# A change to a kernel

A Trainium2 kernel in raw Bass. Each change is traced through the code before it is run; then its result is given, and at the end why.

## The inputs

From the reference program:

~~~python
kernel_name = 'mk_macaron_d1_jaxref_r4_582f08'
_drawn_inputs = setup_inputs
def setup_inputs(seed: int=0):
    np.random.seed(seed)
    _w = jnp.asarray
    def _L0_attn_setup():
        import jax, jax.numpy as jnp
        import numpy as np
        B, S, HID = (2, 512, 256)
        H, DH = (16, 64)
        RAMP = 32
        NEG = -1000000000.0
        def _split_heads(x):
            b, s, _ = x.shape
            return x.reshape(b, s, H, DH).transpose(0, 2, 1, 3)
        key = jax.random.key(seed)
        ks = jax.random.split(key, 6)
        sc = 1.0 / np.sqrt(HID)
        return {'query': jax.random.normal(ks[0], (B, S, HID), dtype=jnp.float32), 'Wq': jax.random.normal(ks[1], (HID, H * DH), dtype=jnp.float32) * sc, 'Wk': jax.random.normal(ks[2], (HID, H * DH), dtype=jnp.float32) * sc, 'Wv': jax.random.normal(ks[3], (HID, H * DH), dtype=jnp.float32) * sc, 'Wo': jax.random.normal(ks[4], (H * DH, HID), dtype=jnp.float32) * sc, 'span_val': jax.random.uniform(ks[5], (1, H, 1, 1), dtype=jnp.float32, minval=0.0, maxval=0.2)}
    _L0_attn_in = _L0_attn_setup()
    def _L0_ffn_setup():
        import jax, jax.numpy as jnp
        import numpy as np
        BLOCK = 16
        _GRID = jnp.array([0.0, 0.5, 1.0, 1.5, 2.0, 3.0, 4.0, 6.0], dtype=jnp.float32)
        _MID = jnp.array([0.25, 0.75, 1.25, 1.75, 2.5, 3.5, 5.0], dtype=jnp.float32)
        def fp4_quant_dequant(x):
            shape = x.shape
            xb = x.reshape(shape[:-1] + (shape[-1] // BLOCK, BLOCK))
            scale = jnp.max(jnp.abs(xb), axis=-1, keepdims=True) / 6.0
            scale = jnp.maximum(scale, jnp.float32(1e-12))
            xn = xb / scale
            idx = jnp.searchsorted(_MID, jnp.abs(xn))
            q = _GRID[idx] * jnp.sign(xn) * scale
            return q.reshape(shape)
        def fp4_linear(x, w):
            xq = fp4_quant_dequant(x)
            wq = fp4_quant_dequant(w)
            return jnp.einsum('bsk,nk->bsn', xq, wq)
        key = jax.random.key(seed)
        k1, k2, k3, k4 = jax.random.split(key, 4)
        H, I = (256, 704)
        x = jax.random.normal(k1, (4, 1024, H), dtype=jnp.float32)
        w_gate = jax.random.normal(k2, (I, H), dtype=jnp.float32) * 0.02
        w_up = jax.random.normal(k3, (I, H), dtype=jnp.float32) * 0.02
        w_down = jax.random.normal(k4, (H, I), dtype=jnp.float32) * 0.02
        return {'x': x, 'w_gate': w_gate, 'w_up': w_up, 'w_down': w_down}
    _L0_ffn_in = _L0_ffn_setup()
    _d = {'L0_attn_query': _L0_attn_in['query'], 'L0_attn_Wq': _L0_attn_in['Wq'], 'L0_attn_Wk': _L0_attn_in['Wk'], 'L0_attn_Wv': _L0_attn_in['Wv'], 'L0_attn_Wo': _L0_attn_in['Wo'], 'L0_attn_span_val': _L0_attn_in['span_val'], 'L0_ffn_w_gate': _L0_ffn_in['w_gate'], 'L0_ffn_w_up': _L0_ffn_in['w_up'], 'L0_ffn_w_down': _L0_ffn_in['w_down']}
    _x0 = _d['L0_attn_query']
    _d['L0_attn_query'] = jax.random.normal(jax.random.fold_in(jax.random.key(seed), 1), (8, 1024, 256), dtype=_x0.dtype)
    del _x0
    return _d
def setup_inputs(seed=0):
    import zlib
    import numpy as np
    out = dict(_drawn_inputs(seed))
    spreads = {}
    factors = {'L0_attn_span_val': 24.762}
    for name, (base, spread) in spreads.items():
        noise = np.random.default_rng([zlib.crc32(name.encode()), seed]).standard_normal(out[name].shape)
        drawn = base * np.exp(spread * noise) if base else spread * noise
        out[name] = jnp.asarray(drawn.astype(out[name].dtype))
    for name, factor in factors.items():
        out[name] = (out[name] * factor).astype(out[name].dtype)
    return out
~~~

## The kernel

This version passes the check below. Parts that the changes do not touch are left out, as marked.

~~~python
from contextlib import ExitStack
import concourse.bass as bass
from concourse import mybir
F32 = mybir.dt.float32
F32R = mybir.dt.float32r
BF16 = mybir.dt.bfloat16
F16 = mybir.dt.float16
I32 = mybir.dt.int32
ALU = mybir.AluOpType
ACT = mybir.ActivationFunctionType
AX = mybir.AxisListType
P = 128
BATCH, SEQ, HID = 8, 1024, 256
HEADS, DH = 16, 64
INNER = 704
TOKENS = BATCH * SEQ
QB = 16
# ... lines 18 to 20 left out
HALF_I = INNER // 2
XB, HB = HID // QB, INNER // QB
MACROS = TOKENS // (2 * P)
UNROLL = 4
# ... lines 25 to 32 left out
QT = SEQ // P
# ... lines 34 to 49 left out
def ffn_weights(nc, ctx, args, wgt):
    sb = lambda name, shape, dt=F32: ctx.enter_context(nc.sbuf_tensor("prep_" + name, shape, dt))
    sem = Sems(nc, ctx, "prep")
# ... lines 53 to 56 left out
    amax, scale, tied, recip = (sb(n, [P, wide // QB]) for n in ("amax", "scale", "tied", "recip"))
    ident = sb("ident", [P, P])
    ps = ctx.enter_context(nc.psum_tensor("prep_ps", [P, 4, 1024], F32))
# ... lines 60 to 117 left out
    def on_tensor(pe):
        pe.wait_ge(sem("ident"), 1)
        for i, (g, k) in enumerate(groups):
# ... lines 121 to 123 left out
            for t in range(IT):
                at = t * HID + k * P if g < 2 else k * IPAD + t * P
                last = nc.tensor.transpose(ps[:, i % 4, t * P:(t + 1) * P], wq[g][:, at:at + P], ident[:])
            last.then_inc(sem("turned"), 1)
# ... lines 128 to 131 left out
            act.wait_ge(sem("turned"), i + 1)
# ... lines 133 to 136 left out
WIDE = 2 * INNER + 2 * HID
XCOL = 2 * INNER
NB = WIDE // QB
def ffn_pass(nc, tag, src, dst, dram, wgt, reload):
    with ExitStack() as ctx:
        sb = lambda name, shape, dt=F32: ctx.enter_context(nc.sbuf_tensor(f"{tag}_{name}", shape, dt))
        sem = Sems(nc, ctx, tag)
# ... lines 144 to 152 left out
        unit = sb("unit", [P, WIDE])
# ... lines 154 to 157 left out
        scale = sb("scale", [P, 2, NB])
# ... lines 159 to 165 left out
        gu_ps = ctx.enter_context(nc.psum_tensor(f"{tag}_gu_ps", [P, 4, 512], F32))
        xT_ps = ctx.enter_context(nc.psum_tensor(f"{tag}_xT_ps", [P, 512], F32))
        hT_ps = ctx.enter_context(nc.psum_tensor(f"{tag}_hT_ps", [P, 1024], F32))
        down_ps = ctx.enter_context(nc.psum_tensor(f"{tag}_down_ps", [P, 512], F32))
# ... lines 170 to 173 left out
        rows = lambda dram_ap, m: dram_ap.rearrange("(m p j) k -> m p (j k)", p=P, j=2)[m]
# ... lines 175 to 191 left out
        def _(sp):
# ... lines 193 to 209 left out
            def body(i, k, r):
# ... lines 211 to 213 left out
                done = i - 2 * UNROLL + 1
# ... lines 215 to 225 left out
        def _(dve):
# ... lines 227 to 241 left out
                    dve.wait_ge(sem("unit"), m)
# ... lines 243 to 249 left out
                    dve.wait_ge(sem("unit"), m + AHEAD_X)
# ... lines 251 to 266 left out
                nc.vector.tensor_scalar(scale[:, par, blk], amax[:, blk], SIXTH, MIN_SCALE, ALU.mult, ALU.max).then_inc(sem("scale"), 1)
# ... lines 268 to 271 left out
                                        ALU.mult).then_inc(sem("unit"), 1)
# ... lines 273 to 284 left out
            def residual(m, k, turn):
                dve.wait_ge(sem("down_done"), 2 * m + 2)
                dve.wait_ge(sem(f"res_loaded{k}"), turn * 16 + 16)
                if has(m - UNROLL):
                    dve.wait_ge(sem(f"stored{k}"), turn * 16)
                nc.vector.scalar_tensor_tensor(out=x_out[:, k, :], in0=down_ps[:], scalar=0.5, in1=x_res[:, k, :],
                                               op0=ALU.mult, op1=ALU.add).then_inc(sem("residual_done"), 1)
# ... lines 292 to 310 left out
        def _(pool):
# ... lines 312 to 319 left out
            def scale_rows(m, par):
                pool.wait_ge(sem("code"), m + 1)
                pool.wait_ge(sem("scale"), m + 1)
                if has(m - 1):
                    pool.wait_ge(sem("x_turned"), m)
                nc.gpsimd.tensor_tensor(blocks_of(x_q[:]), blocks_of(code[:, XCOL:]), per_block(scale[:, par, XCOL // QB:], 2 * XB),
                                        ALU.mult).then_inc(sem("x_q"), 1)
            def scale_inner(m, j, par):
                pool.wait_ge(sem("code"), m + AHEAD_X + 1)
                pool.wait_ge(sem("scale"), m + AHEAD_X + 1)
                if has(m - 2):
                    pool.wait_ge(sem("h_turned"), 2 * m + j - 3)
                nc.gpsimd.tensor_tensor(blocks_of(h_q[:, par, j, :INNER]), blocks_of(code[:, j * INNER:(j + 1) * INNER]),
                                        per_block(scale[:, par, j * HB:(j + 1) * HB], HB), ALU.mult).then_inc(sem("h_q"), 1)
# ... lines 334 to 343 left out
        def _(act):
            act.wait_ge(sem("ident"), 1)
            nc.scalar.activation(minus[:], ident[:], ACT.Copy, scale=-1.0).then_inc(sem("minus"), 1)
            def coarsen(i):
                a, b = set_cols(i)
                act.wait_ge(sem("unit"), i + AHEAD_X + 1)
                nc.scalar.activation(coarse[:, a:b], unit[:, a:b], ACT.Abs, scale=2.0 ** 22).then_inc(sem("coarse"), 1)
            def out_rows(m, part, par):
# ... lines 352 to 354 left out
                nc.scalar.activation(xT[part][:, par].rearrange("p k n -> p (k n)"), xT_ps[:], ACT.Copy).then_inc(sem(("xT_hi", "xT_lo")[part]), 1)
            def out_inner(m, j, part):
# ... lines 357 to 360 left out
                nc.scalar.activation(hT[part][:, j].rearrange("p k n -> p (k n)"), hT_ps[:, :IPAD], ACT.Copy).then_inc(sem(("hT_hi", "hT_lo")[part]), 1)
# ... lines 362 to 386 left out
        def _(pe):
            def turn(out, data, first, last):
                return nc.tensor.matmul(out, data, ident[:], start=first, stop=last, is_transpose=True, skip_group_check=True)
            def turn_rows(m):
# ... lines 391 to 393 left out
                for n, (kt, j) in enumerate((kt, j) for kt in range(KT) for j in range(2)):
                    last = turn(xT_ps[:, n * P:(n + 1) * P], x_q[:, j * HID + kt * P:j * HID + (kt + 1) * P], n == 0, False)
                last.then_inc(sem("x_turned"), 1)
# ... lines 397 to 400 left out
            def turn_inner(m, j, par):
# ... lines 402 to 404 left out
                for kt in range(IT):
                    last = turn(hT_ps[:, kt * P:(kt + 1) * P], h_q[:, par, j, kt * P:(kt + 1) * P], kt % 4 == 0, False)
                last.then_inc(sem("h_turned"), 1)
            def rest_inner(m, j):
                pe.wait_ge(sem("hT_hi"), 2 * m + j + 1)
                for a, b in ((0, 4), (4, IT)):
                    last = nc.tensor.matmul(hT_ps[:, a * P:b * P], minus[:], hT[0][:, j, a:b].rearrange("p k n -> p (k n)"),
                                            start=False, stop=True, skip_group_check=True)
                last.then_inc(sem("h_rest"), 1)
            def product(m, j, par, half):
                passes = [(kt, a, b) for kt in range(KT) for a, b in ((0, 0), (0, 1), (1, 0))]
                for n, (kt, a, b) in enumerate(passes):
                    for c in (2 * half, 2 * half + 1):
                        last = nc.tensor.matmul(gu_ps[:, c, 0:HALF_I], xT[a][:, par, kt, j * P:(j + 1) * P],
                                                gu[b][:, kt, c * HALF_I:(c + 1) * HALF_I],
                                                start=n == 0, stop=n == len(passes) - 1)
                last.then_inc(sem(("gate_done", "up_done")[half]), 1)
# ... lines 422 to 431 left out
            def down_product(m, j):
# ... lines 433 to 436 left out
                for n, (kt, a, b) in enumerate(passes):
                    last = nc.tensor.matmul(down_ps[:, j * HID:(j + 1) * HID], hT[a][:, j, kt, :], down[b][:, kt, :],
                                            start=n == 0, stop=n == len(passes) - 1)
                last.then_inc(sem("down_done"), 1)
# ... lines 441 to 472 left out
SUM_EPS = 1e-8
PSCALE = 2.0 ** 14
VCOLS = 2 * (DH + 1)
VPART = (VCOLS, DH + 1)
CHUNK = 512
# ... lines 478 to 492 stand in the diff
        return [(0, 0, max(w, 2 * P))]
    first = CHUNK if w - CHUNK >= 2 * P else w - 2 * P
    return [(CHUNK - first, 0, first), (CHUNK, first, w - first)]
def starts_rows(b, r):
    return isinstance(r, int) and r == 0 and not (isinstance(b, int) and b == BATCH - 1)
def pair_steps(before, after, fresh, values, rows=False):
    q, k, v, turn_o, wo, turn_x = ([(kind, c, dg) for c in range(n)] for kind, n, dg in (
        ("q", 2, 1), ("k", 2, 1), ("v", 4, 1), ("o_turn", 2, -1), ("wo", 4, -1), ("x_turn", 4, 1)))
    pieces = q + k if after else [None] * 4
    if fresh:
        pieces = turn_x + q + k + v
    if not fresh:
        pieces += v[:2] if values and after else [None] * 2
# ... lines 506 to 563 stand in the diff
    sem = Sems(nc, ctx, "pa")
    names = ("wq", "wk", "wv", "wo")
    raw = [sb("raw_" + n, [P, 2048]) for n in names]
    parts = [[sb(f"{n}_{part}", [P, 2048], F32R) for part in ("hi", "lo")] for n in ("even", "odd")]
    big = sb("big", [P, 1])
    biggest = sb("biggest", [P, 1])
    expo = sb("expo", [P, 1])
    flip = sb("flip", [P, 1])
    unscale = sb("unscale", [P, 1])
    span = sb("span", [P, HEADS])
    index = sb("index", [P, QT], I32)
    place = sb("place", [P, QT])
    mask = sb("mask", [P, QT, HEADS])
    def load(sp):
        for i, n in enumerate(names):
# ... lines 579 to 581 left out
    def store(sp):
        for order, i in enumerate((2, 0, 1, 3)):
            sp.wait_ge(sem("lo"), order + 1)
# ... lines 585 to 604 left out
    def on_pool(pool):
        nc.gpsimd.iota(index[:], [[P, QT]], base=0, channel_multiplier=1).then_inc(sem("index"), 1)
        pool.wait_ge(sem("big"), 1)
        nc.gpsimd.partition_all_reduce(biggest[:], big[:], P, bass.bass_isa.ReduceOp.max).then_inc(sem("biggest"), 1)
        for order, i in enumerate((2, 0, 1, 3)):
# ... lines 610 to 612 left out
            hi, lo = parts[order % 2]
            nc.gpsimd.tensor_tensor(lo[:], raw[i][:], hi[:].bitcast(F32), ALU.subtract).then_inc(sem("lo"), 1)
    def on_scalar(act, first):
        for order, i in list(enumerate((2, 0, 1, 3)))[2 * first:2 * first + 2]:
# ... lines 617 to 623 left out
            nc.scalar.activation(parts[order % 2][0][:], raw[i][:], ACT.Copy).then_inc(sem("hi"), 1)
    def on_vector(dve):
# ... lines 626 to 633 left out
        dve.wait_ge(sem("index"), 1)
# ... lines 635 to 648 left out
        nc.vector.tensor_scalar(raw[3][:], raw[3][:], unscale[:, 0:1], None, ALU.mult).then_inc(sem("o_scaled"), 1)
        nc.vector.tensor_scalar(raw[2][:], raw[2][:], flip[:, 0:1], None, ALU.mult).then_inc(sem("v_scaled"), 1)
    return load, store, stored, on_pool, on_vector, on_scalar
def prepare(nc, args, dram, wgt, keep):
    with ExitStack() as ctx:
# ... lines 654 to 657 left out
        def _(sp):
# ... lines 659 to 663 left out
        def _(pool):
# ... lines 665 to 667 left out
        def _(dve):
            f_vector(dve, a_vector)
        @block.tensor
        def _(pe):
            f_tensor(pe)
        @block.scalar
        def _(act):
            f_scalar(act, a_scalar)
def attention(nc, src, dst, dram, keep):
    with ExitStack() as ctx:
        sb = lambda name, shape, dt=F32: ctx.enter_context(nc.sbuf_tensor("at_" + name, shape, dt))
        pb = lambda name, shape, dt=F32: ctx.enter_context(nc.psum_tensor("at_" + name, shape, dt))
        sem = Sems(nc, ctx, "at")
# ... lines 681 to 689 left out
        xT = [sb(f"xT_{part}", [P, KT, SEQ], F32R) for part in ("hi", "lo")]
        side = {n: [sb(f"{n}_{part}", [P, SEQ], F32R) for part in ("hi", "lo")] for n in "qk"}
        q_st, kh_st, kl_st = ([[sb(f"{n}{i}{a}", [P, SEQ], F32R) for a in range(2)] for i in range(2)] for n in ("q_st", "kh_st", "kl_st"))
        v_masked = sb("v_masked", [P, QT, 4, DH])
        twin_mask = sb("twin_mask", [P, QT, 4])
        v_cols = [sb(f"v_cols{i}", [P, QT, 2, VCOLS], F16) for i in range(2)]
        neg_max = sb("neg_max", [P, 4])
# ... lines 697 to 702 stand in the diff
        o_norm = sb("o_norm", [P, QT, 2, DH])
        oT = [sb(f"oT_{part}", [P, QT, P], F32R) for part in ("hi", "lo")]
        ident, ident_b, causal = sb("ident", [P, P]), sb("ident_b", [P, P], BF16), sb("causal", [P, P], BF16)
        s_ps = [pb(f"s_ps{i}", [P, 2 * CHUNK]) for i in range(2)]
        t_ps = [pb(f"t_ps{i}", [P, CHUNK]) for i in range(2)]
        o_ps = pb("o_ps", [P, CHUNK])
        side_ps = pb("side_ps", [P, CHUNK])
        start_ps = [side_ps, t_ps[0], t_ps[1], o_ps]
        block = ctx.enter_context(nc.Block())
        seq_rows = lambda ap, b: ap.rearrange("(b j p) k -> b p j k", b=BATCH, p=P)[b]
        def over_pairs(eng, start, pair, end):
            def sequence(b, first, last):
                pair(b, 0, 0, not first, True, False, 1)
# ... lines 716 to 718 left out
                pair(b, PAIRS - 1, 1, True, not last, not last, None)
# ... lines 720 to 726 left out
        def _(sp):
# ... lines 728 to 734 left out
            def place(g, par):
# ... lines 736 to 740 left out
                                         side[n][part][a * DH:(a + 1) * DH, :].bitcast(F32)).then_inc(sem(f"{n}_placed{par}"), 16)
            def start():
                load_x(0)
                load_qk(0, 0)
                load_v(0)
# ... lines 746 to 751 stand in the diff
                sp.dma_start(acc[:], seq_rows(src, b)).then_inc(sem("acc_loaded"), 16)
            def store_acc(b, count):
                sp.wait_ge(sem("wo_added"), count * (4 * PAIRS) + AHEAD["wo_added"])
# ... lines 755 to 760 stand in the diff
                if after:
# ... lines 762 to 767 stand in the diff
                sp.wait_ge(sem("wo_added"), g * 4 - 4 + AHEAD["wo_added"])
                sp.dma_start(w_out[par][:].rearrange("p s n -> p (s n)").bitcast(F32),
                             dram["wo"][r].rearrange("p s n -> p (s n)")).then_inc(sem(f"w_out{par}"), 16)
                if isinstance(r, int) and r == 0 and before:
                    store_acc(b - 1, b)
# ... lines 773 to 780 left out
        def _(pool):
# ... lines 782 to 791 left out
            pool.sem_inc(sem("v_cols"), AHEAD["v_cols"])
            def root(n):
                pool.wait_ge(sem("var_eps"), n)
                nc.gpsimd.tensor_tensor(rstd[:], var_eps[:], power[:], ALU.pow).then_inc(sem("rstd"), 1)
            def masks(g, r):
                if g is not None:
                    pool.wait_ge(sem("v_masked"), g * 2)
                    pool.sem_inc(sem("passed_pool"), 1)
# ... lines 800 to 806 stand in the diff
                for c in range(2):
                    pool.wait_ge(sem("v_masked"), 2 * g + (2 * c + 2 - 2 * par))
                    pool.sem_inc(sem("passed_pool"), 1)
                    rows = slice(c * (QT // 2), (c + 1) * (QT // 2))
                    vm = v_masked[:, rows, 2 * par:2 * par + 2, :]
                    nc.gpsimd.tensor_copy(vc[:, rows, :, 0:DH], vm).then_inc(sem("v_hi"), 1)
                    pool.wait_ge(sem("v_hi"), 2 * g + (c + 1))
                    nc.gpsimd.tensor_tensor(vc[:, rows, :, DH + 1:2 * DH + 1], vm, vc[:, rows, :, 0:DH], ALU.subtract).then_inc(sem("v_cols"), 1)
            def outputs(g):
                pool.wait_ge(sem("o_copied"), g * NU + (NU + AHEAD["o_copied"]))
                nc.gpsimd.tensor_tensor(o_sum[:], o_raw[:, :, :DH + 1], o_raw[:, :, DH + 1:], ALU.add).then_inc(sem("o_sum"), 1)
                pool.wait_ge(sem("rden"), g + 1)
                nc.gpsimd.tensor_tensor(o_norm[:].rearrange("p j a d -> p a j d"), o_sum[:, :, :DH].rearrange("p (a j) d -> p a j d", a=2),
                                        rden[:].rearrange("p (a j) -> p a j", a=2).unsqueeze(3).broadcast_to([P, 2, QT, DH]),
                                        ALU.mult).then_inc(sem("o_norm"), 1)
# ... lines 822 to 825 left out
            def pair(b, r, par, before, after, fresh, twin):
                g = b * PAIRS + r
                if after and par == 1:
                    masks(g + 1, 0 if fresh else r + 1)
                if before:
                    outputs(g - 1)
                if after:
# ... lines 833 to 835 left out
            pool.sem_inc(sem("o_sum"), AHEAD["o_sum"])
            over_pairs(pool, start, pair, lambda: outputs(BATCH * PAIRS - 1))
        @block.tensor
        def _(pe):
# ... lines 840 to 842 left out
            def project(w, c, g, par, bank):
                wts = w_qk[par]
                passes = [(kt, s, t) for kt in range(KT) for s, t in ((0, 0), (0, 1), (1, 0))]
                for i, (kt, s, t) in enumerate(passes):
                    last = nc.tensor.matmul(bank[:], wts[:, w, s, kt, :], xT[t][:, kt, c * CHUNK:(c + 1) * CHUNK],
                                            start=i == 0, stop=i == len(passes) - 1)
                last.then_inc(sem(("q_done", "k_done")[w]), 1)
            def project_values(c, g, bank):
# ... lines 851 to 853 left out
                for half in range(2):
                    tokens = slice((2 * c + half) * P, (2 * c + half + 1) * P)
                    for i, (kt, s, t) in enumerate(passes):
                        last = nc.tensor.matmul(bank[:, half * 2 * P:(half + 1) * 2 * P], xT[t][:, kt, tokens], w_v[:, s, kt, :],
                                                start=i == 0, stop=i == len(passes) - 1)
                last.then_inc(sem("v_done"), 1)
            def piece(kind, c, g, gp, par, par_p, prev, bank=side_ps):
# ... lines 861 to 869 left out
                if kind == "x_turn":
                    if c == 0:
                        pe.wait_ge(sem("xn"), g + QT)
                    for i in range(GROUP):
                        last = nc.tensor.transpose(bank[:, i * P:(i + 1) * P],
                                                   xn[:, (c % 2) * GROUP + i, (c // 2) * P:(c // 2 + 1) * P], ident[:])
                    last.then_inc(sem("x_turned"), 1)
                    return "xT_lo", gp + (c + 1)
                if kind == "o_turn":
                    if c == 0:
                        pe.wait_ge(sem("o_norm"), gp + 1)
                    for i in range(GROUP):
                        last = nc.tensor.transpose(side_ps[:, i * P:(i + 1) * P],
                                                   o_norm[:, c * GROUP + i].rearrange("p a d -> p (a d)"), ident[:])
                    last.then_inc(sem("o_turned"), 1)
# ... lines 885 to 888 left out
                for jj in range(2):
                    passes = ((0, 0), (0, 1), (1, 0))
                    for i, (s, t) in enumerate(passes):
                        last = nc.tensor.matmul(side_ps[:, jj * HID:(jj + 1) * HID], oT[s][:, 2 * c + jj, :], w_out[par_p][:, t, :],
                                                start=i == 0, stop=i == 2)
                last.then_inc(sem("wo_done"), 1)
# ... lines 895 to 897 left out
            def scores(n, g, par):
                a, j = UNITS[n]
# ... lines 900 to 902 left out
                pe.wait_ge(sem("exp_done"), g * NU + (n - 1 + AHEAD["exp_done"]))
                chunks = score_chunks(j)
                for ci, (col, k0, w) in enumerate(chunks):
# ... lines 906 to 908 left out
                    nc.tensor.matmul(out, qs, kh_st[par][a][:, k0:k0 + w], start=True, stop=False)
                    last = nc.tensor.matmul(out, qs, kl_st[par][a][:, k0:k0 + w], start=False, stop=not lastc)
                    if lastc:
                        diag = col + j * P - k0
                        last = nc.tensor.matmul(s_ps[n % 2][:, diag:diag + P], ident_b[:], causal[:], start=False, stop=True)
                last.then_inc(sem("scores_done"), 1)
            def turn(i, g):
                n, k0, count = GROUPS[i]
                if k0 == 0:
                    pe.wait_ge(sem("exp_done"), g * NU + (n + 1 + AHEAD["exp_done"]))
                pe.wait_ge(sem("eT_lo"), g * NG + (i - 1 + AHEAD["eT_lo"]))
                for b in range(count):
                    last = nc.tensor.transpose(t_ps[i % 2][:, b * P:(b + 1) * P], e_rows[:, n % 4, (k0 + b) * P:(k0 + b + 1) * P], ident[:])
                last.then_inc(sem("turned"), 1)
            def value(i, g, par):
                n, k0, count = GROUPS[i]
                a, j = UNITS[n]
                pe.wait_ge(sem("eT_lo"), g * NG + (i + 1 + AHEAD["eT_lo"]))
# ... lines 927 to 937 stand in the diff
                for n, (kind, c) in enumerate(START_PIECES):
                    if n == 4:
                        pe.wait_ge(sem("xT_lo"), 4)
                    out.append(piece(kind, c, 0, 0, 0, 1, out[n - 4] if n >= 4 else ("consts", 3), start_ps[n % 4]))
                scores(0, 0, 0)
                scores(1, 0, 0)
            def pair(b, r, par, before, after, fresh, twin):
                g = b * PAIRS + r
                pe.wait_ge(sem("wo_added"), g * 4 - 4 + AHEAD["wo_added"])
                pe.wait_ge(sem("v_masked"), g * 2 + (2 if par else 4))
                prev = ("k_lo", 2 * g + 2)
                for kind, i, dg in pair_steps(before, after, fresh, par == 1, starts_rows(b, r)):
                    if kind == "scores":
                        scores(i, g + dg, par ^ dg)
                    elif kind == "turn":
# ... lines 953 to 958 stand in the diff
                        prev = piece(kind, i, g + 1, g - 1, 1 - par, 1 - par, prev)
            def end():
                g = BATCH * PAIRS - 1
                prev = ("wo_added", 4 * g + AHEAD["wo_added"])
                for kind, c in OUT_PIECES:
                    prev = piece(kind, c, None, g, 0, 1, prev)
            pe.sem_inc(sem("value_done"), AHEAD["value_done"])
            pe.sem_inc(sem("turned"), AHEAD["turned"])
# ... lines 967 to 969 left out
        def _(act):
            def copy_side(out, done, count, signal, scale=1.0, bank=side_ps):
                act.wait_ge(sem(done), count)
                nc.scalar.activation(out, bank[:], ACT.Copy, scale=scale).then_inc(sem(signal), 1)
            def piece(kind, c, g, gp, bank=side_ps):
# ... lines 975 to 977 left out
                elif kind == "o_turn":
                    act.wait_ge(sem("wo_added"), 4 * gp + AHEAD["wo_added"])
                    copy_side(oT[0][:, c * GROUP:(c + 1) * GROUP].rearrange("p j n -> p (j n)"), "o_turned", 2 * gp + (c + 1), "oT_hi")
                elif kind == "x_turn":
                    copy_side(xT[0][:, c // 2, (c % 2) * CHUNK:(c % 2 + 1) * CHUNK], "x_turned", g + (c + 1), "xT_hi", 1.0, bank)
            def exp(n, g, par):
                a, j = UNITS[n]
# ... lines 985 to 1014 stand in the diff
                        copy_out(i, g + dg)
                    elif kind == "x_turn_hi":
                        piece("x_turn", i, b * 4 + 4, None)
                    elif kind.endswith("_hi"):
                        piece(kind[:-3], i, g + 1, g - 1)
            def end():
                for kind, c in OUT_PIECES:
                    piece(kind, c, None, BATCH * PAIRS - 1)
            act.sem_inc(sem("exp_done"), AHEAD["exp_done"])
            act.sem_inc(sem("o_copied"), AHEAD["o_copied"])
            over_pairs(act, start, pair, end)
        @block.vector
        def _(dve):
            def split_side(out, hi, ready, count, signal, scale=1.0, bank=side_ps):
                dve.wait_ge(sem(ready), count)
                nc.vector.scalar_tensor_tensor(out=out, in0=bank[:], scalar=scale, in1=hi.bitcast(F32),
                                               op0=ALU.mult, op1=ALU.subtract).then_inc(sem(signal), 1)
            def piece(kind, c, g, gp, bank=side_ps):
                cols = slice(c * CHUNK, (c + 1) * CHUNK)
                if kind in ("q", "k"):
                    hi, lo = side[kind]
                    split_side(lo[:, cols], hi[:, cols], f"{kind}_hi", 2 * g + (c + 1), f"{kind}_lo", 1.0 / DH if kind == "q" else 1.0, bank)
                elif kind == "v":
                    dve.wait_ge(sem("v_done"), 2 * g + (c + 1))
                    dve.wait_ge(sem("twin_mask"), g + 2)
                    dve.wait_ge(sem("v_cols"), 2 * g + AHEAD["v_cols"])
                    tiles = slice(2 * c, 2 * c + 2)
                    nc.vector.tensor_tensor(v_masked[:, tiles].rearrange("p t a d -> p (t a) d"), bank[:].rearrange("p (r d) -> p r d", d=DH),
                                            twin_mask[:, tiles].rearrange("p t a -> p (t a)").unsqueeze(2).broadcast_to([P, 8, DH]),
                                            ALU.mult).then_inc(sem("v_masked"), 1)
                elif kind == "o_turn":
                    o = [oT[s][:, c * GROUP:(c + 1) * GROUP].rearrange("p j n -> p (j n)") for s in range(2)]
                    split_side(o[1], o[0], "oT_hi", 2 * gp + (c + 1), "oT_lo")
                elif kind == "x_turn":
                    out = [xT[s][:, c // 2, (c % 2) * CHUNK:(c % 2 + 1) * CHUNK] for s in range(2)]
                    split_side(out[1], out[0], "xT_hi", g + (c + 1), "xT_lo", 1.0, bank)
                elif kind == "wo":
                    dve.wait_ge(sem("wo_done"), 4 * gp + (c + 1))
                    rows = acc[:, 2 * c:2 * c + 2, :].rearrange("p j k -> p (j k)")
                    nc.vector.tensor_tensor(rows, side_ps[:], rows, ALU.add).then_inc(sem("wo_added"), 1)
            def row_max(n, g):
                a, j = UNITS[n]
                col = score_chunks(j)[0][0]
                dve.wait_ge(sem("scores_done"), g * NU + (n + 1))
                nc.vector.tensor_reduce(neg_max[:, n % 4:n % 4 + 1], s_ps[n % 2][:, col:col + P * (j + 1)], AX.X, ALU.max,
                                        negate=True).then_inc(sem("max_done"), 1)
            def turn_lo(i, g):
                n, k0, count = GROUPS[i]
# ... lines 1063 to 1068 stand in the diff
                    nc.vector.scalar_tensor_tensor(out=den[:], in0=e_sum[:, par, :], scalar=SUM_EPS * PSCALE, in1=o_sum[:, :, DH],
                                                   op0=ALU.mult, op1=ALU.add).then_inc(sem("den"), 1)
                else:
                    dve.wait_ge(sem("den"), g + 1)
                    nc.vector.reciprocal(rden[:], den[:]).then_inc(sem("rden"), 1)
            def norm_x(n, step):
# ... lines 1075 to 1078 left out
                elif step == QT:
                    dve.wait_ge(sem("stats"), n * QT)
                    dve.sem_inc(sem("passed"), 1)
# ... lines 1082 to 1085 left out
                elif step <= QT + QT // 2:
                    if step == QT + 1:
                        dve.wait_ge(sem("rstd"), n)
                    for j in range(2 * (step - QT - 1), 2 * (step - QT)):
                        nc.vector.tensor_scalar(xn[:, j, :], x[:, j, :], moments[:, j, 0:1], rstd[:, j:j + 1],
                                                ALU.subtract, ALU.mult).then_inc(sem("xn"), 1)
            def start():
                for step in range(QT + QT // 2 + 1):
                    norm_x(1, step)
                for n, (kind, c) in enumerate(START_PIECES):
# ... lines 1096 to 1101 stand in the diff
                    if kind == "norm_x":
                        norm_x(b + 2, i)
                    elif kind == "max":
# ... lines 1105 to 1110 stand in the diff
                        piece("x_turn", i, b * 4 + 4, None)
                    elif kind.endswith("_lo"):
                        if kind == "wo_lo" and i == 0:
                            dve.wait_ge(sem("acc_loaded"), b * 16 + (0 if isinstance(r, int) and r == 0 else 16))
                        piece(kind[:-3], i, g + 1, g - 1)
            def end():
                for step in range(2):
                    normalise(step, BATCH * PAIRS - 1, 1)
                for kind, c in OUT_PIECES:
                    piece(kind, c, None, BATCH * PAIRS - 1)
            nc.vector.memset(power[:], -0.5).then_inc(sem("power"), 1)
            for name in ("eT_lo", "wo_added"):
                dve.sem_inc(sem(name), AHEAD[name])
            over_pairs(dve, start, pair, end)
def macaron(nc, args, out, phases=("ffn1", "attn", "ffn2")):
    dram = {
        "gu": [nc.dram_tensor(f"gu_{part}", (P, KT, 2 * INNER), F32, kind="Internal").ap() for part in ("hi", "lo")],
        "down": [nc.dram_tensor(f"down_{part}", (P, IT, HID), F32, kind="Internal").ap() for part in ("hi", "lo")],
# ... lines 1129 to 1132 left out
    rows = [nc.dram_tensor(f"rows{i}", (TOKENS, HID), F32, kind="Internal").ap() for i in range(2)]
    x = args["x"].rearrange("b s k -> (b s) k")
    y = out.rearrange("b s k -> (b s) k")
    with ExitStack() as ctx:
        keep = {
            "mask": ctx.enter_context(nc.sbuf_tensor("keep_mask", [P, QT, HEADS], F32)),
            "mask_hi": ctx.enter_context(nc.sbuf_tensor("keep_mask_hi", [P, QT, HEADS], F16)),
# ... lines 1140 to 1142 left out
        for n, phase in enumerate(phases):
# ... lines 1144 to 1146 left out
            else:
                with ExitStack() as weights:
                    wgt = {
                        "gu": [weights.enter_context(nc.sbuf_tensor(f"{phase}_w_gu_{part}", [P, KT, 2 * INNER], F32R)) for part in ("hi", "lo")],
                        "down": [weights.enter_context(nc.sbuf_tensor(f"{phase}_w_down_{part}", [P, IT, HID], F32R)) for part in ("hi", "lo")],
# ... lines 1152 to 1173 left out
~~~

## The check

Each version is built for the chip and then run in the instruction-level simulator with its race detector on. The run must end, and the outputs must be finite and agree with the reference within bounds. A version can fail by a data race, a semaphore race, a deadlock, NaN or inf, wrong values, a read of memory that it has not written, or a refusal by the build. The simulator fills memory that was never written with NaN and refuses most reads of bytes that still belong to an earlier tile. The race detector takes semaphore waits and drains, with what follows from them, as order. Queue order serves between TensorE's matmuls and transposes, except in the row-tile case below; on another engine it does not order a compute instruction's write after an earlier compute instruction's read, whatever the distance. It also counts as data races, when nothing orders them, two engines on one PSUM bank and 32-partition quadrant, reads included; two matmuls from different row tiles of one tiling mode into one bank and quadrant; and two Pool instructions in which different Q7 cores both read or both write the same 16 partitions, the cores being counted from each operand's start partition. A wait on an engine's compute instruction covers its earlier compute instructions. Most reads of SBUF or PSUM bytes last written under another tensor's name are refused, padding included.

## Change 1, to the kernel above

~~~diff
--- before.py
+++ after.py
@@ -478,15 +478,27 @@
 GROUP = CHUNK // P
 ORDER = (7, 0, 5, 1, 6, 3, 4, 2)
 UNITS = [(a, j) for a in range(2) for j in ORDER]
-GROUPS = [(n, k0, min(GROUP, j + 1 - k0)) for n, (a, j) in enumerate(UNITS) for k0 in range(0, j + 1, GROUP)]
-NORM = (7, 8)
+FLIPPED = (7,)
+FLIPS = [n for n, (a, j) in enumerate(UNITS) if j in FLIPPED]
+FLIP_AFTER = {n + 2: n for n in FLIPS}
+GROUPS = [(n, k0, min(GROUP, j + 1 - k0)) for n, (a, j) in enumerate(UNITS) if j not in FLIPPED for k0 in range(0, j + 1, GROUP)]
+NORM = (6, 7)
 ROWS_FROM = 8
-SLOTS = (0, 2, 4, 6, 8, 10, 11, 13, 15, 17, 19, 20, 21, 22)
-FRESH_SLOTS = (0, 1, 3, 4, 5, 7, 8, 10, 11, 12, 14, 15, 16, 18, 20, 21, 22, 23)
+SLOTS = (0, 1, 3, 5, 7, 9, 10, 11, 13, 15, 17, 18, 19, 20)
+FRESH_SLOTS = (0, 1, 2, 3, 4, 6, 7, 8, 10, 11, 12, 13, 14, 16, 18, 19, 20, 21)
 NU, NG = len(UNITS), len(GROUPS)
 LAST_GROUP = {n: i for i, (n, _, _) in enumerate(GROUPS)}
 LAG = 3
 EBUF = 6
+VALUES, COPIED = [], []
+for group, (unit, _, _) in enumerate(GROUPS):
+    VALUES.append(("group", group))
+    if LAST_GROUP[unit] == group:
+        COPIED.append(unit)
+        if unit in FLIP_AFTER:
+            VALUES.append(("flip", FLIP_AFTER[unit]))
+            COPIED.append(FLIP_AFTER[unit])
+NV = len(VALUES)
 def score_chunks(j):
     w = P * (j + 1)
     if w <= CHUNK:
@@ -506,58 +518,68 @@
     pieces += turn_o + wo if before else [None] * 6
     if not fresh:
         pieces += v[2:] if values and after else [None] * 2
-    slots = {i: [] for i in range(NG)}
+    slots = {i: [] for i in range(NG + len(FLIPS))}
     for i, piece in zip(FRESH_SLOTS if fresh else SLOTS, pieces, strict=True):
         slots[i].append(piece)
     steps, late_hi, late_lo = [], [], []
     def flush(late):
         steps.extend(late)
         late.clear()
+    def values_of(i, dg):
+        steps.append(("value", i, dg))
+        m = GROUPS[i][0]
+        if LAST_GROUP[m] == i:
+            steps.append(("copy", m, dg))
+            if m in FLIP_AFTER:
+                steps.append(("value_flip", FLIP_AFTER[m], dg))
+                steps.append(("copy", FLIP_AFTER[m], dg))
+    place = -1
     for n in range(NU):
         more = n + 2 < NU or after
         unit = ((n + 2) % NU, (n + 2) // NU)
+        soon = ((n + 1) % NU, (n + 1) // NU)
         if more:
             steps.append(("scores",) + unit)
-        for i in [i for i, (m, _, _) in enumerate(GROUPS) if m == n]:
-            first = GROUPS[i][1] == 0
+        for first, i in enumerate([i for i, (m, _, _) in enumerate(GROUPS) if m == n] or [None]):
+            place += 1
             flush(late_hi)
-            steps.append(("turn", i, 0))
-            if i or before:
-                steps.append(("lo", (i - 1) % NG, (i - 1) // NG))
+            if i is not None:
+                steps.append(("turn", i, 0))
+                if i or before:
+                    steps.append(("lo", (i - 1) % NG, (i - 1) // NG))
             flush(late_lo)
-            if first and more:
+            if not first and more:
                 steps.append(("max",) + unit)
-            if i >= LAG or before:
-                steps.append(("value", (i - LAG) % NG, (i - LAG) // NG))
-                m = GROUPS[(i - LAG) % NG][0]
-                if LAST_GROUP[m] == (i - LAG) % NG:
-                    steps.append(("copy", m, (i - LAG) // NG))
-            if before and i in NORM:
-                steps.append(("norm", NORM.index(i), -1))
-            if rows and i >= ROWS_FROM:
-                steps.append(("norm_x", i - ROWS_FROM, 1))
-            for piece in slots[i]:
+            if i is not None and (i >= LAG or before):
+                values_of((i - LAG) % NG, (i - LAG) // NG)
+            if before and place in NORM:
+                steps.append(("norm", NORM.index(place), -1))
+            if rows and place >= ROWS_FROM:
+                steps.append(("norm_x", place - ROWS_FROM, 1))
+            for piece in slots[place]:
                 flush(late_hi)
                 flush(late_lo)
                 if piece:
                     steps.append(piece)
                     late_hi.append((piece[0] + "_hi",) + piece[1:])
                     late_lo.append((piece[0] + "_lo",) + piece[1:])
+        if soon[0] in FLIPS and (soon[1] == 0 or after):
+            steps.append(("flat_lo",) + soon)
         if more:
             steps.append(("exp",) + unit)
+            if unit[0] in FLIPS:
+                steps.append(("flat_hi",) + unit)
     flush(late_hi)
     flush(late_lo)
     if not after:
         steps.append(("lo", NG - 1, 0))
         for i in range(NG - LAG, NG):
-            steps.append(("value", i, 0))
-            if LAST_GROUP[GROUPS[i][0]] == i:
-                steps.append(("copy", GROUPS[i][0], 0))
+            values_of(i, 0)
     return steps
 START_PIECES = [("x_turn", c) for c in range(4)] + [("q", 0), ("q", 1), ("k", 0), ("k", 1)] + [("v", c) for c in range(4)]
 OUT_PIECES = [("o_turn", 0), ("o_turn", 1), ("wo", 0), ("wo", 1), ("wo", 2), ("wo", 3)]
 PIECES = ("x_turn", "q", "k", "v", "o_turn", "wo")
-AHEAD = {"exp_done": 2, "eT_lo": 2, "value_done": NG + 1, "o_copied": 1, "wo_added": 5, "v_cols": 2, "turned": NG,
+AHEAD = {"exp_done": 2, "eT_lo": 2, "value_done": NV + 1, "o_copied": 1, "wo_added": 5, "v_cols": 2, "turned": NG,
          "o_sum": 1}
 def attention_weights(nc, ctx, args, dram, keep):
     sb = lambda name, shape, dt=F32: ctx.enter_context(nc.sbuf_tensor("pa_" + name, shape, dt))
@@ -697,6 +719,8 @@
         e_rows = sb("e_rows", [P, 4, SEQ])
         e_sum = sb("e_sum", [P, 2, NU])
         eT = [sb(f"eT_{part}", [P, EBUF, CHUNK], F16) for part in ("hi", "lo")]
+        e_flat = [sb(f"e_flat{f}", [P, 2, P * (UNITS[n][1] + 1)], F16) for f, n in enumerate(FLIPS)]
+        eT_flip = [sb(f"eT_flip{f}", [P, 2 * (UNITS[n][1] + 1), P], F16) for f, n in enumerate(FLIPS)]
         o_raw = sb("o_raw", [P, NU, VCOLS])
         o_sum = sb("o_sum", [P, NU, DH + 1])
         den, rden = (sb(n, [P, NU]) for n in ("den", "rden"))
@@ -746,6 +770,12 @@
                 load_qk(1, 1)
                 load_acc(0)
                 place(0, 0)
+            def flip(f, g):
+                sp.wait_ge(sem("flat_lo"), g * len(FLIPS) + f + 1)
+                sp.sem_inc(sem("passed_sp"), 1)
+                sp.wait_ge(sem("value_done"), g * NV + (VALUES.index(("flip", FLIPS[f])) + 1 - NV + AHEAD["value_done"]))
+                sp.sem_inc(sem("passed_sp"), 1)
+                sp.dma_start_transpose(eT_flip[f][:], e_flat[f][:].rearrange("p s k -> p (s k)")).then_inc(sem(f"flipped{f}"), 16)
             def load_x(b):
                 sp.dma_start(x[:], seq_rows(src, b)).then_inc(sem("x_loaded"), 16)
             def load_acc(b):
@@ -755,6 +785,7 @@
                 sp.dma_start(seq_rows(dst, b), acc[:]).then_inc(sem("stored"), 16)
             def pair(b, r, par, before, after, fresh, twin):
                 g = b * PAIRS + r
+                flip(0, g)
                 if isinstance(r, int) and r == 0 and not (isinstance(b, int) and b == BATCH - 1):
                     sp.wait_ge(sem("xn"), b * QT + QT)
                     load_x(b + 1)
@@ -762,6 +793,7 @@
                     sp.wait_ge(sem("k_done"), g * 2 + 2)
                     load_qk(r + 2, par)
                     place(g + 1, 1 - par)
+                flip(1, g)
                 if par == 0:
                     sp.wait_ge(sem("v_masked"), g * 2 + 4)
                     load_v(twin)
@@ -800,7 +832,7 @@
                 nc.gpsimd.tensor_copy(twin_mask[:], keep["mask"][:, :, bass.ds(r * 2, 4)]).then_inc(sem("twin_mask"), 2)
             def values(g, r, par):
                 vc = v_cols[par]
-                pool.wait_ge(sem("value_done"), g * NG - NG + AHEAD["value_done"])
+                pool.wait_ge(sem("value_done"), g * NV - NV + AHEAD["value_done"])
                 pool.sem_inc(sem("passed_pool"), 1)
                 nc.gpsimd.tensor_copy(vc[:, :, :, DH], keep["mask_hi"][:, :, bass.ds(r * 2, 2)]).then_inc(sem("v_edge"), 1)
                 nc.gpsimd.tensor_copy(vc[:, :, :, 2 * DH + 1], keep["mask_lo"][:, :, bass.ds(r * 2, 2)]).then_inc(sem("v_edge"), 1)
@@ -927,11 +959,21 @@
                 if i == 0:
                     pe.wait_ge(sem("v_cols"), 2 * g + (2 + AHEAD["v_cols"]))
                 if k0 == 0:
-                    pe.wait_ge(sem("o_copied"), g * NU + (n + AHEAD["o_copied"]))
+                    pe.wait_ge(sem("o_copied"), g * NU + (COPIED.index(n) + AHEAD["o_copied"]))
                 for b in range(count):
                     for s in range(2):
                         last = nc.tensor.matmul(o_ps[:, :VPART[s]], eT[s][:, i % EBUF, b * P:(b + 1) * P], v_cols[par][:, k0 + b, a, :VPART[s]],
                                                 start=k0 + b == 0 and s == 0, stop=k0 + b == j and s == 1)
+                last.then_inc(sem("value_done"), 1)
+            def value_flip(n, g, par):
+                a, j = UNITS[n]
+                f = FLIPS.index(n)
+                pe.wait_ge(sem(f"flipped{f}"), g * 16 + 16)
+                pe.wait_ge(sem("o_copied"), g * NU + (COPIED.index(n) + AHEAD["o_copied"]))
+                for b in range(j + 1):
+                    for s in range(2):
+                        last = nc.tensor.matmul(o_ps[:, :VPART[s]], eT_flip[f][:, s * (j + 1) + b, :], v_cols[par][:, b, a, :VPART[s]],
+                                                start=b == 0 and s == 0, stop=b == j and s == 1)
                 last.then_inc(sem("value_done"), 1)
             def start():
                 out = []
@@ -953,6 +995,8 @@
                         turn(i, g)
                     elif kind == "value":
                         value(i, g + dg, par ^ (dg & 1))
+                    elif kind == "value_flip":
+                        value_flip(i, g + dg, par ^ (dg & 1))
                     elif kind == "x_turn":
                         prev = piece(kind, i, b * QT + QT, b * 4 + 4, 1 - par, 1 - par, prev)
                     elif kind in PIECES:
@@ -985,30 +1029,45 @@
                 col = score_chunks(j)[0][0]
                 w = P * (j + 1)
                 act.wait_ge(sem("max_done"), g * NU + (n + 1))
-                act.wait_ge(sem("turned"), g * NG + (LAST_GROUP[(n - 4) % NU] + 1 + (n - 4) // NU * NG + AHEAD["turned"]))
+                if (n - 4) % NU in FLIPS:
+                    act.wait_ge(sem("flat_lo"), g * len(FLIPS) + (FLIPS.index((n - 4) % NU) + 1 + (n - 4) // NU * len(FLIPS)))
+                else:
+                    act.wait_ge(sem("turned"), g * NG + (LAST_GROUP[(n - 4) % NU] + 1 + (n - 4) // NU * NG + AHEAD["turned"]))
                 nc.scalar.activation(e_rows[:, n % 4, :w], s_ps[n % 2][:, col:col + w], ACT.Exp, bias=neg_max[:, n % 4:n % 4 + 1],
                                      accum_out=e_sum[:, par, a * QT + j:a * QT + j + 1]).then_inc(sem("exp_done"), 1)
+            def flat_hi(n, g):
+                f = FLIPS.index(n)
+                w = P * (UNITS[n][1] + 1)
+                act.wait_ge(sem("exp_done"), g * NU + (n + 1 + AHEAD["exp_done"]))
+                if not (isinstance(g, int) and g == 0):
+                    act.wait_ge(sem(f"flipped{f}"), g * 16)
+                nc.scalar.activation(e_flat[f][:, 0, :], e_rows[:, n % 4, :w], ACT.Copy, scale=PSCALE).then_inc(sem("flat_hi"), 1)
             def turn_hi(i, g):
                 n, k0, count = GROUPS[i]
                 act.wait_ge(sem("turned"), g * NG + (i + 1 + AHEAD["turned"]))
-                act.wait_ge(sem("value_done"), g * NG + (i - EBUF + 1 + AHEAD["value_done"]))
+                read = VALUES.index(("group", (i - EBUF) % NG)) + 1 + (i - EBUF) // NG * NV
+                act.wait_ge(sem("value_done"), g * NV + (read + AHEAD["value_done"]))
                 nc.scalar.activation(eT[0][:, i % EBUF, :count * P], t_ps[i % 2][:, :count * P], ACT.Copy, scale=PSCALE).then_inc(sem("eT_hi"), 1)
             def copy_out(n, g):
                 a, j = UNITS[n]
-                act.wait_ge(sem("value_done"), g * NG + (LAST_GROUP[n] + 1 + AHEAD["value_done"]))
-                if n == 0:
+                done = VALUES.index(("flip", n) if n in FLIPS else ("group", LAST_GROUP[n])) + 1
+                act.wait_ge(sem("value_done"), g * NV + (done + AHEAD["value_done"]))
+                if n == COPIED[0]:
                     act.wait_ge(sem("o_sum"), g + AHEAD["o_sum"])
                 nc.scalar.activation(o_raw[:, a * QT + j, :], o_ps[:, :VCOLS], ACT.Copy).then_inc(sem("o_copied"), 1)
             def start():
                 for n, (kind, c) in enumerate(START_PIECES):
                     piece(kind, c, 0, None, start_ps[n % 4])
                 exp(0, 0, 0)
+                flat_hi(0, 0)
                 exp(1, 0, 0)
             def pair(b, r, par, before, after, fresh, twin):
                 g = b * PAIRS + r
                 for kind, i, dg in pair_steps(before, after, fresh, par == 1, starts_rows(b, r)):
                     if kind == "exp":
                         exp(i, g + dg, par ^ dg)
+                    elif kind == "flat_hi":
+                        flat_hi(i, g + dg)
                     elif kind == "turn":
                         turn_hi(i, g)
                     elif kind == "copy":
@@ -1063,6 +1122,12 @@
                 dve.wait_ge(sem("eT_hi"), g * NG + (i + 1))
                 nc.vector.scalar_tensor_tensor(out=eT[1][:, i % EBUF, :count * P], in0=t_ps[i % 2][:, :count * P], scalar=PSCALE,
                                                in1=eT[0][:, i % EBUF, :count * P], op0=ALU.mult, op1=ALU.subtract).then_inc(sem("eT_lo"), 1)
+            def flat_lo(n, g):
+                f = FLIPS.index(n)
+                w = P * (UNITS[n][1] + 1)
+                dve.wait_ge(sem("flat_hi"), g * len(FLIPS) + f + 1)
+                nc.vector.scalar_tensor_tensor(out=e_flat[f][:, 1, :], in0=e_rows[:, n % 4, :w], scalar=PSCALE, in1=e_flat[f][:, 0, :],
+                                               op0=ALU.mult, op1=ALU.subtract).then_inc(sem("flat_lo"), 1)
             def normalise(step, g, par):
                 if step == 0:
                     dve.wait_ge(sem("o_sum"), g + (1 + AHEAD["o_sum"]))
@@ -1096,6 +1161,7 @@
                     piece(kind, c, 0, None, start_ps[n % 4])
                 row_max(0, 0)
                 row_max(1, 0)
+                flat_lo(0, 0)
             def pair(b, r, par, before, after, fresh, twin):
                 g = b * PAIRS + r
                 for kind, i, dg in pair_steps(before, after, fresh, par == 1, starts_rows(b, r)):
@@ -1105,6 +1171,8 @@
                         row_max(i, g + dg)
                     elif kind == "lo":
                         turn_lo(i, g + dg)
+                    elif kind == "flat_lo":
+                        flat_lo(i, g + dg)
                     elif kind == "norm":
                         normalise(i, g - 1, 1 - par)
                     elif kind == "x_turn_lo":
~~~

### Trace

1. Hunks in order.
 - Constants: `FLIPPED`, `FLIPS`, `FLIP_AFTER`, a shorter `GROUPS`, new `NORM`, `SLOTS` and `FRESH_SLOTS`, and `VALUES`, `COPIED`, `NV`. `LAG = 3` and `EBUF = 6` stay.
 - `pair_steps`: slots indexed by `place`; new steps `value_flip`, `flat_lo`, `flat_hi`.
 - `AHEAD["value_done"]` becomes `NV + 1`.
 - SBUF: `e_flat0/1`, `eT_flip0/1`, fp16.
 - SP: `flip` with `dma_start_transpose`, semaphores `flipped0/1`, called twice per pair.
 - Pool `values`: its wait counts in `NV`.
 - PE: `value` waits by `COPIED.index(n)`; new `value_flip`.
 - ACT: `exp`, `flat_hi`, `turn_hi`, `copy_out`, `start`, `pair`.
 - DVE: `flat_lo` and its calls.

2. Constants by hand. `ORDER` puts j=7 at n=0 and n=8, so `FLIPS = [0, 8]` and `FLIP_AFTER = {2: 0, 10: 8}`. Per half the other j are 0,5,1,6,3,4,2, with 1,2,1,2,1,2,1 groups: 10. NG was 24 and is now 20; NV = 22. Groups: n=1 has 0, n=2 has 1 and 2, n=3 has 3, n=4 has 4 and 5, through n=15 with 19. `COPIED` begins 1, 2, 0, 3.

3. Do slots match places? The None entries at n=0 and n=8 give 22 places, 0 to 21. `SLOTS` has 14 entries up to 20 and `FRESH_SLOTS` 18 up to 21. The pieces number 14 and 18, as `strict=True` asks. `norm_x` needs steps 0 to 12; places 8 to 21 give 0 to 13. These counts agree.

4. Does `exp` overwrite `e_rows` too early? exp(4,g) reuses slot 0 of unit 0 and waits `flat_lo` at 2g+1; exp(12,g) waits 2g+2; exp(0,g) takes the `turned` branch for unit 12 of the pair before. `flat_lo` itself waits on `flat_hi`, so both reads of unit 0 are covered. Closed by `act.wait_ge(sem("flat_lo"), ...)`.

5. `e_flat` and `eT_flip`. `flat_hi(n, g)` waits `flipped{f}` at 16g, so the earlier transpose has finished reading. `flat_lo` fills half 1, and SP waits for it at 2g+f+1. For `eT_flip`, SP waits for `value_done` at the flip entry of pair g-1. `value_flip` waits `flipped{f}` at 16g+16, the full increment of the one transfer in flight. Block s*8+b of the [128, 2048] source lands as `eT_flip[f][:, s * (j + 1) + b, :]`, 16 blocks in all. The Trainium skill asks for a 2-byte dtype, an SBUF destination and an SP or ACT queue; fp16 on SP satisfies it, and both transposes come from one stream.

6. Can SP jam? flip(0,g) needs flat_lo(0,g), made in `start` or at n=15 of the pair before. flip(1,g) needs flat_lo(8,g), made at n=7, and stands after place(g+1), whose last k piece lies at place 5, or 8 when fresh. value_flip(8,g) comes after group 12's value, at group 15, place 17. `store_acc` waits for wo pieces late in the same pair, which depend on nothing SP issues afterward. No cycle shows in the printed lines.

7. `o_ps` and `o_raw`. `value` for unit n waits for `COPIED.index(n)` copies of this pair; unit 1 waits index 0, unit 2 index 1, flip 0 index 2, unit 3 index 3. `copy_out` waits for the matching `VALUES` index. The first copy is now unit 1 and `n == COPIED[0]` puts the `o_sum` wait there. This ordering holds.

8. `eT` ring, within a pair. `turn_hi(i, g)` writes `eT[0][:, i % EBUF, ...]` and waits for the value of group `(i - EBUF) % NG`. For i=6 that is group 0, slot 0 both times. For i=19, slot 1, it waits for group 13, slot 1. These close.

9. `eT` ring across pairs. Does the group it waits for hold the same slot? With NG = 24, 24 % 6 = 0 and it did. Now 20 % 6 = 2. For i=0 of pair g+1, `(0 - 6) % 20` = 14, and 14 % 6 = 2, yet the write goes to slot 0. Slot 0's last user in pair g is group 18 (18 % 6 = 0). For i=1 the wait is for group 15 (slot 3), while slot 1 was last used by group 19. For i=2 to 5 the last users are groups 14 to 17 and the waits name 16 to 19, later values on the in-order PE, so those are covered.

10. When is group 18 of pair g read? `values_of((i - LAG) % NG, ...)` puts value(18, g) at i=1 of pair g+1, after turn(0), value(17, g) and turn(1). turn_hi(0, g+1) is released by `turned` for turn(0), and by the `value_done` threshold for group 14 of pair g, already reached. Nothing in `turn_hi` waits for value(18, g).

11. Does another wait order them? value(18, g) waits `eT_lo` at g*20 + 19 + 2, the low half of group 18 itself. turn(1, g+1) waits `eT_lo` at (g+1)*20 + 2, the low half of group 19 of pair g. Neither refers to group 0 of pair g+1. On ACT, the copies before turn_hi(0, g+1) concern units that finish no later than group 16's value, n=13. So ACT's write of slot 0 and PE's read `eT[s][:, i % EBUF, ...]` have no order in either direction.

12. Widths overlap: group 18 is the second group of unit 14 (j=4), k0=4, count 1, columns 0 to 127; group 0 is j=0, count 1, the same columns. So the same bytes are shared, in `eT[0]`. DVE's turn_lo(0, g+1) also writes `eT[1]` slot 0 after only `eT_hi`, likewise unordered with value(18, g). For slot 1, group 19 (j=2, 3 tiles) meets group 1 (4 tiles); value(19, g) comes at i=2, and turn_hi(1, g+1) waits only for group 15. The fault recurs at every pair boundary, starting with pair 0 to pair 1.

13. `t_ps[i % 2]` across pairs: 20 is even, so parity carries. Group 19 uses bank 1 and group 0 bank 0; turn(0, g+1) waits for the low half of group 18. That ring stays sound.

14. Space, in bytes per partition. Printed attention tensors with the new 16384: about 169680. The sizes implied by use for x, xn, acc (24576), w_qk (8192), w_v (4096) and w_out (4096) bring 210640, against about 208 KiB usable on the Trainium skill's figure; the small rest lies partly in left-out lines, so the total stays tight and no refusal follows from what is printed.

15. Weighing. The only fault that the lines establish is the `eT` ring losing its alignment because NG is no longer a multiple of `EBUF`. It exists on every schedule as an unordered write against a read, met on the first pass from pair 0 to pair 1, and would likely corrupt attention values as well. The race detector should name it before any comparison. A build refusal over space is a distant second. The forecast is a data race on `eT` slots 0 and 1.

Verdict before the run: it fails with a data race (chance of passing: 4 in 100).

### Result

The version failed with a data race.

~~~text
RaceCondition: Single-core race (core 0)
READ(at_eT_hi) without proper synchronization with prior op WRITE(at_eT_hi) which is Activation instruction #372, but this READ is only synchronized with Activation instructions through #371.
Prior Instruction I-12319 : ACT Activation wait:S[at_value_done]>=R[Activation_tmp_12316] out=[dt.float16@at_eT_hi_set:[[3072, 128], [1, 128]]] in=[dt.float32@at_t_ps0_set:[[512, 128], [1, 128]], 0, 16384, 0] func=ActivationFunctionType.Copy  update:S[at_eT_hi]++1
Current Instruction I-5956 :  PE Matmult wait:S[at_eT_lo]>=R[PE_tmp_5953] out=[dt.float32@at_o_ps_set:[[512, 128], [1, 130]]] in=[dt.float16@at_v_cols0_set+1170:[[2080, 128], [1, 130]], dt.float16@at_eT_hi_set:[[3072, 128], [1, 128]]] start_tensor_calc=False stop_tensor_calc=False tile_size=(128, 128) tile_position=(0, 0) 
~~~

## Trying a fix

Steps 9 to 12 found it: ACT #372 writes group 0's 128 columns at `at_eT_hi` offset 0, and the PE read with `v_cols0+1170` (row 4, a=1) is group 18. `NG` = 20 breaks the six-slot ring; a divisor, `EBUF = 5`, realigns both halves and every boundary slot.

~~~diff
--- before.py
+++ after.py
@@ -490,5 +490,5 @@
 LAST_GROUP = {n: i for i, (n, _, _) in enumerate(GROUPS)}
 LAG = 3
-EBUF = 6
+EBUF = 5
 VALUES, COPIED = [], []
 for group, (unit, _, _) in enumerate(GROUPS):
~~~

With five slots, group i and group (i - 5) % 20 share a slot across pairs, so `turn_hi` waits for the true last reader and `turn_lo` inherits that order through `eT_hi`. The awaited value stands two turns earlier on PE, given `LAG = 3`, so no cycle arises. Space falls by 2048 bytes per partition. What remains is a fault hidden behind the first, chiefly the transpose layout or an order in left-out lines; a pass is more likely. Chance of passing: 77 in 100.

The patched version passed the check.

The run confirms that `EBUF = 5` passes the whole check; the patched version was not run on a chip. The patch cures the fault: both `eT_hi` and `eT_lo` follow the same depth, so no second place needs mending. It keeps every part of the change and gives up one ring slot, so `turn_hi` waits for a value one group later than with six slots.

## Why change 1 failed

The rule is arithmetic of the code: waiting for group `(i - EBUF) % NG`, taken alone, protects every slot across pairs only if `NG` is a multiple of `EBUF`; otherwise the first `NG % EBUF` slots are left open. Before the change that held, 24 groups over six slots.

A chip could be harmed (not run): the Trainium skill's architecture page calls unsynchronised access between engines a real hazard, and here value(18) can read the next pair's group 0.

The trace in hindsight. Step 9 decided it; steps 10 to 12 found the reader, the missing order and the shared columns. The first result already settles the space doubt in step 14, since that version was built and ran. The patched version keeps the same flips, transposes and slot lists, so its pass also supports steps 3 to 7. Step 6 on SP and step 14's shapes for x, xn, acc and the weights rested partly on left-out lines.

To carry over. When a change alters how many items pass through a ring per iteration, recompute the count modulo the ring depth and check, for the first items of the next iteration, that the awaited item is the last user of the slot being written or a later item on the same in-order engine, or that another wait orders that last use before the write.
